# Selective state-space scan with gating, then top-2 mixture-of-experts layer

A Trainium2 kernel in raw Bass, and a series of changes to it. Each change is traced through the code, then its result is given.

The kernel runs a convolution, projections and a selective scan over four batches of 256 positions. It then normalises the rows, picks two of eight experts per token and scatters the rows by GpSimd indirect DMA into `xe_dram`, 320 slots per expert. For each expert, weights and rows are split into high and low parts (`w2hi`, `w2lo` and the like), which TensorE multiplies into PSUM. VectorE multiplies the results by the gates and adds them to the running rows that `fetch` brought from `out` into `so_far`; `send_results` scatters the sums in `eo` back to `out`. Each engine has its own instruction stream, and named semaphores with cumulative counts order every exchange between engines and DMAs.

## The inputs

The reference program's inputs, by name, type and shape:

~~~text
x: float32 [4, 256, 256]
ctx_1024: float32 [4, 256, 128]
L0_xattn_in_proj_w: float32 [256, 128]
L0_xattn_conv_w: float32 [256, 4]
L0_xattn_conv_b: float32 [256]
L0_xattn_x_proj_w: float32 [40, 256]
L0_xattn_dt_proj_w: float32 [256, 8]
L0_xattn_dt_proj_b: float32 [256]
L0_xattn_A_log: float32 [256, 16]
L0_xattn_D: float32 [256]
L0_ffn_Wg: float32 [256, 8]
L0_ffn_w1: float32 [8, 256, 1024]
L0_ffn_w2: float32 [8, 1024, 256]
~~~

## The kernel

This version passes the check below. Parts that the changes do not touch are left out, as marked.

~~~python
from contextlib import ExitStack
import numpy as np
import concourse.bass as bass
from concourse import mybir
F32 = mybir.dt.float32
F32R = mybir.dt.float32r
BF16 = mybir.dt.bfloat16
U32 = mybir.dt.uint32
ALU = mybir.AluOpType
ACT = mybir.ActivationFunctionType
AX = mybir.AxisListType
P = 128
B, L, DM = 4, 256, 256
DC = 128
DI, DS, TAPS, DR = 256, 16, 4, 8
EC = DI // P
T = B * L
TILES = T // P
BT = L // P
NE, TOPK, DFF = 8, 2, 1024
CAP = (5 * T * TOPK // NE + 3) // 4
SLOTS = NE * CAP
ET = (CAP + P - 1) // P
EROWS = [min(P, CAP - t * P) for t in range(ET)]
FC = DFF // P
KC = DM // P
ROW = DM + 2
DROPPED = 8192.0
EPS = 1e-5
CB, DSK, CONVW, ALOG = 0, 1, 2, 2 + TAPS
DTB = ALOG + DS
NCH = DTB + 1
CID, CTRI, CDST = 0, P, 2 * P
CIOTA = CDST + TILES
CBASE = CIOTA + NE
CEND = CBASE + BT * NE
NCONST = CEND + BT * NE
BC = 2 * DS
XPC = 2 * BC
WP = 4
FP = FC // WP
PAIRS = DS // 2
STEPS = B * PAIRS
DRING = 4
CASTS = 2
HRING = 3
SUMS = 2
SLOTS_DA = 2
W1_LATER = 4
EXP_SET = "natural_log_exp_and_others"
YBANK, CBANK, BBANK, WBANK, DABANK = 0, 1, 2, 3, 4
V0BANK = DABANK + 2
XBANK = [CBANK] + [BBANK] * (B - 1)
TOPAT, PLACEAT, PICKAT, SLOTAT = 2 * BT * NE, 4 * BT * NE, 6 * BT * NE, 10 * BT * NE
FAR = 8192.0
HALVED = (0, 1, 3, 9, 17) + tuple(PAIRS * b + p for b in range(1, B) for p in (0, 5)) + (28, 30, 31)
def halves(g):
    return sum(1 for n in HALVED if n <= g)
def c_bank(g):
    return WBANK if g == STEPS - 1 else CBANK
def cols(b):
    return slice(b * L, (b + 1) * L)
def tiles_range(b):
    return range(b * BT, (b + 1) * BT)
def tiles_of(b):
    return slice(b * BT, (b + 1) * BT)
def build(nc, x, ctx_t, inproj_t, xproj_t, dt_small, conv_w, chan, wg, w1, w2, consts, slot_numbers, sel,
          out):
    xe_dram = nc.dram_tensor("expert_rows", [SLOTS, ROW], F32, kind="Internal").ap()
    b_dram = nc.dram_tensor("b_rows", [B, DS, L], F32, kind="Internal").ap()
    with ExitStack() as ctx:
        def alloc(stack, name, shape, dt=F32):
            return stack.enter_context(nc.sbuf_tensor(name, shape, dt))
        def sb(name, shape, dt=F32):
            return alloc(ctx, name, shape, dt)
# ... lines 76 to 121 left out
        def sm(name, shape, dt=F32):
            return alloc(scan_mem, name, shape, dt)
# ... lines 124 to 157 left out
        so_far = sb("so_far", [P, ET, DM])
        ps = ctx.enter_context(nc.psum_tensor("ps", [P, 8, 2 * L], F32))
        y = ps[:, YBANK, :].rearrange("p (t e) -> p t e", e=DI)
        def by_chunk(bank):
            return ps[:, bank, :].rearrange("p (c t) -> p c t", c=EC)
        def places(b):
            bank = DABANK if b == B - 1 else BBANK
            return ps[:, bank, 0:BT * NE].rearrange("p (t e) -> p t e", e=NE)
        def decays(r):
            return ps[:, DABANK + 2 * r:DABANK + 2 * r + 2, :]
        s = {n: ctx.enter_context(nc.semaphore(n)) for n in (
            "ones_made ctx_in0 ctx_in inp_in dts_in xps_in x_in0 x_in small_in sel_in sel_done w1_in w2_in xe_in fill_made mean_neg xe_zeroed xe_filled "
            "cw_in ch_in cw_done const_done dtb_in skip_done opened weights_sum xe0_psum wdt_psum wdt_done cv_step cv_done conv_psum u_done "
            "xp_psum hi_done brow_done brow_out b_lo_in b_hi_in stack_done v_psum "
            "sp_abs sp_relu sp_exp sp_ln sp_d sp_t sp_w delta_done du_done a_exp a_neg "
            "z_stats z_var z_rstd z_mean z_scale zs_done zt_psum zt_done wg_psum wg_done "
            "b_psum b_done c_psum da_done half_done scan_done dbu_done first_dbu mult_half mult_done ysum_done "
            "gate_done x1_done ln_var ln_eps ln_rstd ln_neg ln_scale xn_done xt_psum xt_done lg_psum top_bias top_exp "
            "oh_done pos_psum row_done0 row_done1 rowhi_done rowlo_done gates_done slots_done scattered0 scattered1 takes_done numbers_in meta_in "
            "w1hi_done w1lo_done w2hi_done w2lo_done xet_psum xthi_done xtlo_done meta_done "
            "h_psum hthi_done htlo_done o_psum o_done r_psum last_psum so_far_set so_far_in0 so_far_in1 so_far_in2 r_done res_out x1_out dve_step").split()}
        block = ctx.enter_context(nc.Block())
        @block.sync
        def _(sp):
            sp.dma_start(ctxs[:, cols(0)], ctx_t[:, cols(0)]).then_inc(s["ctx_in0"], 16)
            sp.dma_start(xps[:], xproj_t).then_inc(s["xps_in"], 16)
            sp.dma_start(xnat[:, tiles_of(0), :], x[:, tiles_of(0), :]).then_inc(s["x_in0"], 16)
            sp.dma_start(brow[0:XPC, 0:BC], sel).then_inc(s["sel_in"], 16)
            sp.dma_start(cst[:], consts).then_inc(s["small_in"], 16)
            sp.dma_start(wgs[:], wg).then_inc(s["small_in"], 16)
            sp.dma_start(ctxs[:, L:T], ctx_t[:, L:T]).then_inc(s["ctx_in"], 16)
            sp.dma_start(xnat[:, BT:TILES, :], x[:, BT:TILES, :]).then_inc(s["x_in"], 16)
            sp.dma_start(numbers[:], slot_numbers).then_inc(s["numbers_in"], 16)
            sp.dma_start(dtb[:], dt_small[0:1, 2 * DI:3 * DI].to_broadcast([P, DI])).then_inc(s["dtb_in"], 16)
            def spread_b(b):
                sp.wait_ge(s["brow_done"], b + 1)
                sp.dma_start(b_dram[b], brow[0:DS, :]).then_inc(s["brow_out"], 16)
# ... lines 195 to 200 left out
            def x1_to_out(b):
                sp.wait_ge(s["x1_done"], b + 1)
                sp.dma_start(out[cols(b)].rearrange("(t p) d -> p t d", p=P), x1[:, tiles_of(b), :]
                             ).then_inc(s["x1_out"], 16)
            spread_b(0)
            sp.wait_ge(s["fill_made"], 1)
            sp.dma_start(xe_dram.rearrange("(t p) r -> p t r", p=P),
                         fill[:, None, :].to_broadcast([P, SLOTS // P, ROW])).then_inc(s["xe_filled"], 16)
            spread_b(1)
            spread_b(2)
# ... lines 211 to 218 left out
            def rows_in(e):
                sp.dma_start(xe[:, 0:2, :], xe_dram[e * CAP:e * CAP + 2 * P].rearrange("(t p) r -> p t r", p=P)).then_inc(s["xe_in"], 16)
                sp.dma_start(xe[0:EROWS[2], 2, :], xe_dram[e * CAP + 2 * P:(e + 1) * CAP]).then_inc(s["xe_in"], 16)
            sp.wait_ge(s["scattered0"], 16 * (B - 1) * BT * TOPK)
            rows_in(0)
            x1_to_out(3)
            def w1_load(e):
                sp.wait_ge(s["w1hi_done"], WP * e)
                sp.wait_ge(s["w1lo_done"], WP * e)
                sp.dma_start(w1raw[:], w1[e]).then_inc(s["w1_in"], 16)
            w1_load(1)
            for e in range(1, NE):
                if e == 1:
                    sp.wait_ge(s["xet_psum"], KC)
                    sp.wait_ge(s["scattered1"], 16 * BT * TOPK)
                    rows_in(1)
                    sp.dma_start(meta0[:, 0:2, :], xe_dram[0:2 * P, DM:ROW].rearrange("(t p) r -> p t r", p=P)
                                 ).then_inc(s["meta_in"], 16)
                    sp.dma_start(meta0[0:EROWS[2], 2, :], xe_dram[2 * P:CAP, DM:ROW]
                                 ).then_inc(s["meta_in"], 16)
                if e > 1:
                    sp.wait_ge(s["xet_psum"], e - 1 + KC)
# ... lines 241 to 243 left out
                    w1_load(e)
                sp.wait_ge(s["w2hi_done"], WP * e)
                sp.wait_ge(s["w2lo_done"], WP * e)
                sp.dma_start(w2raw[:], w2[e]).then_inc(s["w2_in"], 16)
            sp.wait_ge(s["x1_out"], 16 * B)
            sp.wait_ge(s["res_out"], 16 * NE * ET)
        @block.gpsimd
        def _(pool):
# ... lines 252 to 256 left out
            def z_rstd(n, tiles):
                pool.wait_ge(s["z_stats"], n)
                nc.gpsimd.tensor_scalar(vz[:, tiles], mvz[:, tiles, 1], EPS, None, ALU.add).then_inc(s["z_var"], 1)
                pool.wait_ge(s["z_var"], n)
                nc.gpsimd.tensor_tensor(rz[:, tiles], vz[:, tiles], nhalf[:, tiles], ALU.pow
# ... lines 262 to 272 left out
            pool.wait_ge(s["a_exp"], 1)
            nc.gpsimd.tensor_scalar(anegs[:], anegs[:], -1.0, None, ALU.mult).then_inc(s["a_neg"], 1)
            pool.wait_ge(s["small_in"], 32)
            z_rstd(1, tiles_of(0))
# ... lines 277 to 292 left out
            def softplus_d(b):
                pool.wait_ge(s["sp_exp"], b + 1)
                nc.gpsimd.tensor_scalar(spd, spe, 1.0, -1.0, ALU.add, ALU.add).then_inc(s["sp_d"], 1)
            def softplus_w(b):
                pool.wait_ge(s["sp_t"], b + 1)
                pool.wait_ge(s["sp_d"], b + 1)
                nc.gpsimd.tensor_tensor(spt, spt, spd, ALU.subtract).then_inc(s["sp_w"], 1)
            def softplus_delta(b):
                pool.wait_ge(s["sp_ln"], b + 1)
                pool.wait_ge(s["sp_w"], b + 1)
                nc.gpsimd.tensor_tensor(delta[:, :, cols(b)], spl, spt, ALU.add).then_inc(s["delta_done"], EC)
            def delta_u(b):
                pool.wait_ge(s["delta_done"], EC * (b + 1))
                nc.gpsimd.tensor_tensor(du[:, :, cols(b)], delta[:, :, cols(b)], u[:, :, cols(b)], ALU.mult
                                        ).then_inc(s["du_done"], 1)
            def add_x(b):
                pool.wait_ge(s["gate_done"], b + 1)
                nc.gpsimd.tensor_tensor(x1[:, tiles_of(b), :], x1[:, tiles_of(b), :], xnat[:, tiles_of(b), :], ALU.add
                                        ).then_inc(s["x1_done"], 1)
# ... lines 312 to 318 left out
            def send(j):
                b = j // BT
                pool.wait_ge(s["gates_done"], b + 1)
                pool.wait_ge(s["slots_done"], b + 1)
                pool.wait_ge(s["xn_done"], j + 1)
                for k in range(TOPK):
                    nc.gpsimd.indirect_dma_start(
                        xe_dram, bass.IndirectOffsetOnAxis(ap=sloti[:, j, k:k + 1], axis=0),
                        xrow[:, j, k, :], None, bounds_check=SLOTS - 1, oob_is_err=False
                    ).then_inc(s["scattered0"], 16)
            for j in range(1, STEPS):
                b, p = divmod(j - DRING, PAIRS)
# ... lines 331 to 346 left out
                    send(0 if p == 1 else 1)
                if b == 3 and p in (2, 3):
                    send(p)
                drive(j)
            for m in range(WP // 2):
                fs = slice(m * FP * P, (m + 1) * FP * P)
                pool.wait_ge(s["w1hi_done"], m + 1)
                nc.gpsimd.tensor_tensor(w1lo[:, :, fs], w1raw[:, :, fs], w1hi[:, :, fs].bitcast(F32),
                                        ALU.subtract).then_inc(s["w1lo_done"], 1)
            for j in tiles_range(B - 2):
                send(j)
            pool.wait_ge(s["ln_eps"], B)
            nc.gpsimd.tensor_tensor(rx[:, tiles_of(B - 1)], vx[:, tiles_of(B - 1)], nhalf[:, tiles_of(B - 1)], ALU.pow
                                    ).then_inc(s["ln_rstd"], 1)
            pool.wait_ge(s["ln_rstd"], B)
            pool.wait_ge(s["mean_neg"], 1)
            nc.gpsimd.tensor_tensor(nmx[:, tiles_of(B - 1)], pmx[:], rx[:, tiles_of(B - 1)], ALU.mult
                                    ).then_inc(s["ln_scale"], 1)
            for j in tiles_range(B - 1)[1:]:
                nc.gpsimd.tensor_scalar(xrow[:, j, 0, 0:DM], x1[:, j, :], mvx[:, j, 0:1], rx[:, j:j + 1],
                                        ALU.subtract, ALU.mult).then_inc(s["row_done1"], 1)
            nc.gpsimd.tensor_scalar(nrx[:, tiles_of(B - 1)], rx[:, tiles_of(B - 1)], -1.0, None, ALU.mult
                                    ).then_inc(s["ln_neg"], 1)
            pool.wait_ge(s["ln_neg"], B)
            pool.wait_ge(s["oh_done"], B)
            nc.gpsimd.tensor_tensor(ntop[:, tiles_of(B - 1)], top[:, tiles_of(B - 1), 0], nrx[:, tiles_of(B - 1)], ALU.mult
                                    ).then_inc(s["top_bias"], 1)
            pool.wait_ge(s["xe_in"], 32)
            pool.wait_ge(s["weights_sum"], B)
            for j in tiles_range(B - 1):
                ins = nc.gpsimd.tensor_scalar(xrow[:, j, :, DM], etop[:, j, 0:TOPK], rsum[:, j:j + 1], None, ALU.mult)
            ins.then_inc(s["gates_done"], 1)
            pool.wait_ge(s["gates_done"], B)
            pool.wait_ge(s["slots_done"], B)
            for k in range(TOPK):
                for t in range(BT):
                    j = (B - 1) * BT + t
                    if k:
                        pool.wait_ge(s["xn_done"], j + 1)
                    else:
                        pool.wait_ge(s[f"row_done{t}"], 1)
                    nc.gpsimd.indirect_dma_start(
                        xe_dram, bass.IndirectOffsetOnAxis(ap=sloti[:, j, k:k + 1], axis=0),
                        xrow[:, j, k, :], None, bounds_check=SLOTS - 1, oob_is_err=False
                    ).then_inc(s["scattered1"], 16)
            def low_w2(e, m):
                fs = slice(m * FP, (m + 1) * FP)
                pool.wait_ge(s["w2hi_done"], WP * e + m + 1)
                nc.gpsimd.tensor_tensor(w2lo[:, fs, :], w2raw[:, fs, :], w2hi[:, fs, :].bitcast(F32),
                                        ALU.subtract).then_inc(s["w2lo_done"], 1)
            def fetch(e):
                pool.wait_ge(s["meta_done"], 2 * (e + 1 if e else 2))
                if e >= 1:
                    pool.wait_ge(s["res_out"], 16 * ET * e)
                for t in range(ET):
                    nc.gpsimd.indirect_dma_start(
                        so_far[0:EROWS[t], t, :], None, out,
                        bass.IndirectOffsetOnAxis(ap=dst[0:EROWS[t], e * ET + t, :], axis=0),
                        bounds_check=T - 1, oob_is_err=False).then_inc(s[f"so_far_in{t}"], 16)
            def send_results(e):
                for t in range(ET):
                    pool.wait_ge(s["r_done"], ET * e + t + 1)
                    nc.gpsimd.indirect_dma_start(
                        out, bass.IndirectOffsetOnAxis(ap=dst[0:EROWS[t], e * ET + t, :], axis=0),
                        eo[0:EROWS[t], t, :], None, bounds_check=T - 1, oob_is_err=False
                    ).then_inc(s["res_out"], 16)
            pool.wait_ge(s["xthi_done"], KC)
            nc.gpsimd.memset(so_far[:], 0.0).then_inc(s["so_far_set"], 1)
            pool.wait_ge(s["so_far_set"], 1)
            pool.wait_ge(s["x1_out"], 16 * B)
            for e in range(NE):
                pool.wait_ge(s["w2_in"], 16 * (e + 1))
                if e == 0:
                    pool.wait_ge(s["w2lo_done"], WP // 2)
                if e == NE - 1:
                    send_results(e - 1)
                else:
                    for m in range(0 if e else WP // 2, WP):
                        low_w2(e, m)
                        if m == WP - 2 and e >= 1:
                            send_results(e - 1)
                fetch(e)
            send_results(NE - 1)
        @block.scalar
        def _(act):
            act.dma_start(inps[:], inproj_t).then_inc(s["inp_in"], 16)
            act.dma_start(ch[:], chan).then_inc(s["ch_in"], 16)
            act.dma_start(dts[:], dt_small).then_inc(s["dts_in"], 16)
            act.dma_start(cwb[:], conv_w[None, :, :].to_broadcast([P, TAPS, DI])).then_inc(s["cw_in"], 16)
            nc.scalar.preload_act_table(ACT.Silu)
            def z_silu(tiles, scaled):
                act.wait_ge(s["z_scale"], scaled)
                for j in tiles:
                    ins = nc.scalar.activation(zs[:, j, :], xnat[:, j, :], ACT.Silu,
                                               bias=nmz[:, j:j + 1], scale=rz[:, j:j + 1])
                ins.then_inc(s["zs_done"], 1)
            def u_silu(b, bank):
                act.wait_ge(s["conv_psum"], b)
                for c in range(EC):
                    nc.scalar.activation(u[:, c, cols(b)], by_chunk(bank)[:, c, :], ACT.Silu,
                                         bias=ch[:, c, CB:CB + 1]).then_inc(s["u_done"], 1)
            def hi_rows(b):
                nc.scalar.activation(stack[:, cols(b)], ps[0:XPC, XBANK[b], 0:L], ACT.Copy).then_inc(s["hi_done"], 1)
            def b_rows(b):
                act.wait_ge(s["xp_psum"], b + 1)
                if b:
                    act.wait_ge(s["brow_out"], 16 * b)
                nc.scalar.activation(brow[0:DS, :], ps[0:DS, XBANK[b], 0:L], ACT.Copy).then_inc(s["brow_done"], 1)
            def decay_exps(b, bank):
# ... lines 456 to 459 left out
                else:
                    for c in range(EC):
                        nc.scalar.activation(spe[:, c, :], ps[:, bank + c, 0:L], ACT.Abs,
                                             bias=ch[:, c, DTB:DTB + 1]).then_inc(s["sp_abs"], 1)
                act.wait_ge(s["sp_abs"], EC + b)
                nc.scalar.activation(spe, spe, ACT.Exp, scale=-1.0).then_inc(s["sp_exp"], 1)
            def logs(b):
                act.wait_ge(s["sp_exp"], b + 1)
                nc.scalar.activation(spl, spe, ACT.Ln, bias=1.0).then_inc(s["sp_ln"], 1)
            def z_turned(b):
                act.wait_ge(s["zt_psum"], b + 1)
                nc.scalar.activation(zst[:, tiles_of(b), :], ps[:, WBANK, :].rearrange("p (j d) -> p j d", j=BT),
                                     ACT.Copy).then_inc(s["zt_done"], 1)
            def b_copy(j, bank):
                act.wait_ge(s["b_psum"], j + 1)
                nc.scalar.activation(bsb[0][:, 2 * j:2 * j + 2, :], by_chunk(bank), ACT.Copy
                                     ).then_inc(s["b_done"], 1)
# ... lines 477 to 491 left out
            def x1_turned(b):
                act.wait_ge(s["xt_psum"], b + 1)
                if b:
                    act.wait_ge(s["lg_psum"], b)
                nc.scalar.activation(xnt[:], by_chunk(BBANK), ACT.Copy).then_inc(s["xt_done"], 1)
            def normalise(j):
                act.wait_ge(s["ln_scale"], j // BT + 1)
                nc.scalar.activation(xrow[:, j, :, 0:DM],
                                     x1[:, j:j + 1, :].to_broadcast([P, TOPK, DM]), ACT.Identity,
                                     bias=nmx[:, j:j + 1], scale=rx[:, j:j + 1]).then_inc(s["xn_done"], 1)
            def row_scales(b):
                act.wait_ge(s["ln_rstd"], b + 1)
# ... lines 504 to 509 left out
            def top_exp(b):
                if b < B - 1:
                    act.wait_ge(s["oh_done"], b + 1)
                    for j in range(b * BT, (b + 1) * BT):
                        ins = nc.scalar.activation(ntop[:, j:j + 1], top[:, j, 0:1], ACT.Copy, scale=nrx[:, j:j + 1])
                    ins.then_inc(s["top_bias"], 1)
                act.wait_ge(s["top_bias"], b + 1)
                for j in range(b * BT, (b + 1) * BT):
                    ins = nc.scalar.activation(etop[:, j, :], top[:, j, :], ACT.Exp, bias=ntop[:, j:j + 1],
                                               scale=rx[:, j:j + 1])
                ins.then_inc(s["top_exp"], 1)
            def weigh(b):
                act.wait_ge(s["weights_sum"], b + 1)
                act.wait_ge(s["const_done"], 1)
                for j in tiles_range(b):
                    ins = nc.scalar.activation(xrow[:, j, :, DM], etop[:, j, 0:TOPK], ACT.Copy,
                                               scale=rsum[:, j:j + 1])
                ins.then_inc(s["gates_done"], 1)
            def split_w1(e, m):
                fs = slice(m * FP * P, (m + 1) * FP * P)
                act.wait_ge(s["w1_in"], 16 * (e + 1))
                act.wait_ge(s["h_psum"], FC * e)
                nc.scalar.activation(w1hi[:, :, fs], w1raw[:, :, fs], ACT.Copy
                                     ).then_inc(s["w1hi_done"], 1)
            def split_w2(e, m):
                fs = slice(m * FP, (m + 1) * FP)
                act.wait_ge(s["w2_in"], 16 * (e + 1))
                act.wait_ge(s["o_psum"], e)
                nc.scalar.activation(w2hi[:, fs, :], w2raw[:, fs, :], ACT.Copy).then_inc(s["w2hi_done"], 1)
# ... lines 539 to 569 left out
            def silu_pieces(b, bank, tiles, scaled):
                nc.scalar.preload_act_table(ACT.Silu)
                u_silu(b, bank)
                z_silu(tiles, scaled)
                nc.scalar.preload_act_table_set(EXP_SET)
# ... lines 575 to 599 left out
                        for j in range((b - 1) * BT, b * BT):
                            normalise(j)
                    if p == (4 if b == B - 1 else 6):
                        top_exp(b - 1)
                    if p == (5 if b == B - 1 else 7):
                        weigh(b - 1)
                if b == B - 1 and p in (1, 4):
                    for m in range(WP // 2):
                        split_w1(0, m + (WP // 2 if p == 4 else 0))
                if b == B - 1 and p in (5, 6):
                    for m in range(WP // 2):
                        split_w2(0, m + (WP // 2 if p == 6 else 0))
                if p == (7, 7, 6, 2)[b]:
                    z_turned(b)
            x1_turned(B - 1)
            act.wait_ge(s["ln_scale"], B)
            for t in range(BT):
                j = (B - 1) * BT + t
                if t == 0:
                    nc.scalar.activation(xrow[:, j, 0, 0:DM], x1[:, j, :], ACT.Identity,
                                         bias=nmx[:, j:j + 1], scale=rx[:, j:j + 1]).then_inc(s["row_done0"], 1)
                act.wait_ge(s[f"row_done{t}"], 1)
                nc.scalar.activation(rowhi[:, t, :], xrow[:, j, 0, 0:DM], ACT.Copy
                                     ).then_inc(s["rowhi_done"], 1)
            top_exp(B - 1)
            def second_row(j):
                nc.scalar.activation(xrow[:, j, 1, 0:DM], x1[:, j, :], ACT.Identity,
                                     bias=nmx[:, j:j + 1], scale=rx[:, j:j + 1]).then_inc(s["xn_done"], 1)
            def rows_hi(e):
                act.wait_ge(s["xet_psum"], e + KC)
                nc.scalar.activation(xthi[:, :, bass.ds(e * CAP, CAP)], ps[:, 6:8, 0:CAP], ACT.Copy
                                     ).then_inc(s["xthi_done"], 1)
            def hidden_hi(e, f):
                act.wait_ge(s["h_psum"], e * FC + f + 1)
                nc.scalar.activation(hthi[:, f, :], ps[:, f % 4, 0:CAP], ACT.Relu).then_inc(s["hthi_done"], 1)
            def expert(e, first, last):
                for f in range(FC):
                    hidden_hi(e, f)
                    if f < WP and not first:
                        split_w2(e, f)
# ... lines 640 to 658 left out
        def _(pe):
            pe.wait_ge(s["ones_made"], 1)
            def keep_clock(n, bank):
                for _ in range(n):
                    nc.tensor.matmul(ps[:, bank, 0:P], onesf[:], onesf[:], start=True, stop=True)
            def x_proj(b, c, bank):
                return nc.tensor.matmul(ps[0:XPC, bank, 0:L], xps[:, c, :], u[:, c, cols(b)],
                                        start=(c == 0), stop=(c == EC - 1))
            def dt_bias(bank):
                for c in range(EC):
                    for t in range(BT):
                        nc.tensor.matmul(by_chunk(bank)[:, c, t * P:(t + 1) * P], dtb[:, c * P:(c + 1) * P], ident,
                                         start=(c == 0 and t == 0), stop=False, is_transpose=True,
                                         skip_group_check=True)
            def dt_part(b, k, bank):
                for c in range(EC):
                    ins = nc.tensor.matmul(by_chunk(bank)[:, c, :], wdt[:, k, c * P:(c + 1) * P],
                                           u[:, k, cols(b)], start=False, stop=(k == EC - 1),
                                           skip_group_check=True)
                return ins
            def first_dt(k):
                for c in range(EC):
                    ins = nc.tensor.matmul(ps[:, V0BANK + c, 0:L], wdt[:, k, c * P:(c + 1) * P], u[:, k, cols(0)],
                                           start=(k == 0), stop=(k == EC - 1))
                return ins
# ... lines 684 to 739 left out
            def add_zeros(n):
                for i in range(n):
                    nc.tensor.matmul(y[:, i % BT, 0:P], fill[:, 0:P], onesf[:], start=False, stop=False,
                                     skip_group_check=True)
            def turn(rows, first, last):
                for c in range(KC):
                    for t in range(BT):
# ... lines 747 to 751 left out
            def turn_x1(b):
                pe.wait_ge(s["x1_done"], b + 1)
                turn(x1[:, tiles_of(b), :], True, True).then_inc(s["xt_psum"], 1)
            def logits(b):
                pe.wait_ge(s["wg_done"], 1)
# ... lines 757 to 772 left out
            def counts(b):
                pe.wait_ge(s["oh_done"], b + 1)
                before = places(b)
                if b < B - 1:
                    counts_so_far(b)
                for k in range(TOPK):
                    last = nc.tensor.matmul(before, tri[:], oh[:, tiles_of(b), k, :], start=False, stop=False,
                                            skip_group_check=True)
                    for t in range(1, BT):
                        last = nc.tensor.matmul(before[:, t:BT, :], ones[:], oh[:, b * BT:(b + 1) * BT - t, k, :],
                                                start=False, stop=False, skip_group_check=True)
                last.then_inc(s["pos_psum"], 1)
            keep_clock(6, V0BANK)
            pe.wait_ge(s["inp_in"], 16)
# ... lines 787 to 802 left out
            def project(b, bank):
                for c in range(EC):
                    ins = x_proj(b, c, bank)
                ins.then_inc(s["xp_psum"], 1)
# ... lines 807 to 888 left out
            def place_rows(c):
                for t in range(ET):
                    nc.tensor.matmul(ps[:, 6 + c, t * P:(t + 1) * P],
                                     xe[:, t, c * P:(c + 1) * P], ident, start=(t == 0), stop=False,
                                     is_transpose=True, skip_group_check=True)
# ... lines 894 to 907 left out
            def split_mm(out_, hi_a, lo_a, hi_b, lo_b, start, stop):
                nc.tensor.matmul(out_, hi_a, hi_b, start=start, stop=False)
                nc.tensor.matmul(out_, hi_a, lo_b, start=False, stop=False)
                return nc.tensor.matmul(out_, lo_a, hi_b, start=False, stop=stop)
            def turn_rows(e):
                pe.wait_ge(s["xe_in"], 32 * (e + 1))
                for c in range(KC):
                    for t in range(ET):
                        ins = nc.tensor.transpose(ps[:, 6 + c, t * P:(t + 1) * P], xe[:, t, c * P:(c + 1) * P], ident)
                ins.then_inc(s["xet_psum"], 1)
# ... lines 918 to 926 left out
                def hidden_part(f, c):
                    fs = slice(f * P, (f + 1) * P)
                    return split_mm(ps[:, f % 4, 0:CAP], w1hi[:, c, fs], w1lo[:, c, fs],
                                    xthi[:, c, slots], xtlo[:, c, slots], c == 0, c == KC - 1)
# ... lines 931 to 967 left out
                def out_part(f, c):
                    cs = slice(c * P, (c + 1) * P)
                    return split_mm(ps[:, 4 + c, 0:CAP], w2hi[:, f, cs], w2lo[:, f, cs],
                                    hthi[:, f, :], htlo[:, f, :], f == 0, f == FC - 1)
                def last_part(f, t):
                    rows = slice(t * P, t * P + EROWS[t])
                    return split_mm(ps[0:EROWS[t], 4 + t, 0:DM], hthi[:, f, rows], htlo[:, f, rows],
                                    w2hi[:, f, :], w2lo[:, f, :], f == 0, f == FC - 1)
# ... lines 976 to 992 left out
            def take(part, t, c, last):
                return nc.tensor.matmul(ps[:, 6 + c, 0:CAP], part[:, t, c * P:(c + 1) * P], takes[:, t, :],
                                        start=False, stop=last, skip_group_check=True)
# ... lines 996 to 1013 left out
        def _(dve):
            linked = [0]
            def link(ins):
                linked[0] += 1
                ins.then_inc(s["dve_step"], 1)
                dve.wait_ge(s["dve_step"], linked[0])
            def open_slot(r):
                nc.vector.memset(decays(r).rearrange("p b (n t) -> p b n t", t=L)[:, :, :, 0:1], 0.0
                                 ).then_inc(s["scan_done"], 1)
            def z_stats(tiles):
                for j in tiles:
                    ins = nc.vector.bn_stats(stats[:, j, :], xnat[:, j, :])
                return ins
            def z_variance(tiles, ins):
                link(ins)
                for j in tiles:
                    ins = nc.vector.bn_aggr(mvz[:, j, :], stats[:, j, :])
                ins.then_inc(s["z_stats"], 1)
# ... lines 1032 to 1123 left out
            def gate_y(b):
                dve.wait_ge(s["zt_done"], b + 1)
                dve.wait_ge(s["ysum_done"], PAIRS * (b + 1))
                rows = (zst if b == B - 1 else x1)[:, tiles_of(b), :]
                nc.vector.tensor_tensor(rows, y[:], zst[:, tiles_of(b), :], ALU.mult).then_inc(s["gate_done"], 1)
            def row_stats(b):
                dve.wait_ge(s["x1_done"], b + 1)
                for j in range(b * BT, (b + 1) * BT):
                    ins = nc.vector.bn_stats(stats[:, j, :], x1[:, j, :])
                return ins
            def variance(b, ins):
                link(ins)
                for j in range(b * BT, (b + 1) * BT):
                    ins = nc.vector.bn_aggr(mvx[:, j, :], stats[:, j, :])
                ins.then_inc(s["ln_var"], 1)
            def choose(b):
# ... lines 1140 to 1142 left out
                def lg(j):
                    return ps[:, BBANK, (j % BT) * NE:(j % BT + 1) * NE]
# ... lines 1145 to 1151 left out
                nc.vector.tensor_tensor(
                    oh[:, tiles, :, :],
                    cst[:, None, None, CIOTA:CIOTA + NE].to_broadcast([P, BT, TOPK, NE]),
                    topi[:, :, 0:TOPK, None].to_broadcast([P, BT, TOPK, NE]), ALU.is_equal
                ).then_inc(s["oh_done"], 1)
            def find_key(b):
                dve.wait_ge(s["oh_done"], b + 1)
                link(nc.vector.tensor_tensor(none0[:], oh[:, tiles_of(b), 0, 0], oh[:, tiles_of(b), 1, 0], ALU.add))
                link(nc.vector.tensor_scalar(none0[:], none0[:], -FAR, FAR, ALU.mult, ALU.add))
                dve.wait_ge(s["pos_psum"], b + 1)
                at = places(b)
                link(nc.vector.tensor_tensor(key[:], at[:, :, 0], none0[:], ALU.add))
                dve.wait_ge(s["numbers_in"], 16)
                for t in range(BT):
                    nc.vector.tensor_scalar(takes[:, t, :], numbers[:], key[:, t:t + 1], None, ALU.is_equal
                                            ).then_inc(s["takes_done"], 1)
                for t in range(BT):
                    dve.wait_ge(s["rowhi_done"], t + 1)
                    nc.vector.tensor_tensor(rowlo[:, t, :], xrow[:, b * BT + t, 0, 0:DM],
                                            rowhi[:, t, :].bitcast(F32), ALU.subtract).then_inc(s["rowlo_done"], 1)
            def place(b):
                tiles = tiles_of(b)
                dve.wait_ge(s["pos_psum"], b + 1)
                at = places(b)
                link(nc.vector.tensor_tensor(over[:], at, cst[:, CEND:CEND + BT * NE].rearrange("p (t e) -> p t e", e=NE),
# ... lines 1177 to 1184 left out
                link(nc.vector.tensor_reduce(slot, picked, AX.X, ALU.add))
                nc.vector.tensor_copy(sloti[:, tiles, :], slot).then_inc(s["slots_done"], 1)
            def sum_weights(b):
                tiles = tiles_of(b)
                dve.wait_ge(s["top_exp"], b + 1)
                link(nc.vector.tensor_reduce(rsum[:, tiles], etop[:, tiles, :], AX.X, ALU.add))
                nc.vector.reciprocal(rsum[:, tiles], rsum[:, tiles]).then_inc(s["weights_sum"], 1)
            def low_w1(e, m):
                fs = slice(m * FP * P, (m + 1) * FP * P)
                dve.wait_ge(s["w1hi_done"], WP * e + m + 1)
                nc.vector.tensor_tensor(w1lo[:, :, fs], w1raw[:, :, fs], w1hi[:, :, fs].bitcast(F32),
                                        ALU.subtract).then_inc(s["w1lo_done"], 1)
            scan(0)
            lo_rows(0)
            for g in range(STEPS):
# ... lines 1200 to 1207 left out
                if b == 0:
                    if p == 1:
                        dve.wait_ge(s["wg_psum"], 1)
                        nc.vector.scalar_tensor_tensor(
                            out=wgs[:], in0=ps[:, BBANK:BBANK + 1, 0:NE].to_broadcast([P, KC, NE]), scalar=-1.0 / DM,
                            in1=wgs[:], op0=ALU.mult, op1=ALU.add).then_inc(s["wg_done"], 1)
                    if p == 1:
                        dve.wait_ge(s["x_in"], 16)
# ... lines 1216 to 1236 left out
            nc.vector.tensor_tensor(x1[:, tiles_of(last), :], zst[:, tiles_of(last), :], xnat[:, tiles_of(last), :],
                                    ALU.add).then_inc(s["x1_done"], 1)
            variance(last, row_stats(last))
            dve.wait_ge(s["ln_var"], B)
            nc.vector.tensor_scalar(vx[:, tiles_of(last)], mvx[:, tiles_of(last), 1], EPS, None, ALU.add
                                    ).then_inc(s["ln_eps"], 1)
            nc.vector.tensor_scalar(pmx[:], mvx[:, tiles_of(last), 0], -1.0, None, ALU.mult).then_inc(s["mean_neg"], 1)
            choose(last)
            find_key(last)
            place(last)
            sum_weights(last)
            def low_w2(e, m):
                fs = slice(m * FP, (m + 1) * FP)
                dve.wait_ge(s["w2hi_done"], WP * e + m + 1)
                if e or m:
                    dve.wait_ge(s["w2lo_done"], WP * e + m)
                nc.vector.tensor_tensor(w2lo[:, fs, :], w2raw[:, fs, :], w2hi[:, fs, :].bitcast(F32),
                                        ALU.subtract).then_inc(s["w2lo_done"], 1)
            def metas(e, first):
                if first:
                    dve.wait_ge(s["meta_in"], 32)
                else:
                    dve.wait_ge(s["xe_in"], 32 * (e + 1))
# ... lines 1260 to 1265 left out
            def rows_lo(e):
                slots = bass.ds(e * CAP, CAP)
                dve.wait_ge(s["xthi_done"], e + KC)
                nc.vector.tensor_tensor(xtlo[:, :, slots], ps[:, 6:8, 0:CAP], xthi[:, :, slots].bitcast(F32),
                                        ALU.subtract).then_inc(s["xtlo_done"], 1)
            def hidden_lo(e, f):
                dve.wait_ge(s["hthi_done"], e * FC + f + 1)
                nc.vector.scalar_tensor_tensor(out=htlo[:, f, :], in0=ps[:, f % 4, 0:CAP], scalar=0.0,
                                               in1=hthi[:, f, :].bitcast(F32), op0=ALU.max,
                                               op1=ALU.subtract).then_inc(s["htlo_done"], 1)
            def gated_rows(e):
                dve.wait_ge(s["r_psum"], e + 1)
                for t in range(ET):
                    dve.wait_ge(s[f"so_far_in{t}"], 16 * (e + 1))
                    rows = slice(0, EROWS[t])
                    nc.vector.scalar_tensor_tensor(
                        out=eo[rows, t, :], in0=ps[rows, 6 + t // 2, (t % 2) * DM:(t % 2 + 1) * DM],
                        scalar=gates[rows, bass.ds(e * ET + t, 1), 0], in1=so_far[rows, t, :],
                        op0=ALU.mult, op1=ALU.add).then_inc(s["r_done"], 1)
            def last_rows():
                for t in range(ET):
                    dve.wait_ge(s["last_psum"], t + 1)
                    dve.wait_ge(s[f"so_far_in{t}"], 16 * NE)
                    rows = slice(0, EROWS[t])
                    nc.vector.scalar_tensor_tensor(
                        out=eo[rows, t, :], in0=ps[rows, 4 + t, 0:DM], scalar=gates[rows, (NE - 1) * ET + t:(NE - 1) * ET + t + 1, 0],
                        in1=so_far[rows, t, :], op0=ALU.mult, op1=ALU.add).then_inc(s["r_done"], 1)
            def expert(e, first, last):
                for f in range(FC):
                    hidden_lo(e, f)
                    if first and f < WP // 2:
                        low_w2(0, f)
                    if f == (1 if last else 3) and not first:
                        gated_rows(e - 1)
                    if last and f in (3, 4, 5, 6):
                        low_w2(e, f - 3)
                if not last:
                    for m in range(FP if first else 0):
                        low_w1(1, m)
                    metas(e + 1, False)
                    if first:
                        metas(0, True)
                    rows_lo(e + 1)
                    for m in range(FP if first else 0, WP):
                        low_w1(e + 1, m)
            for c in range(KC):
                dve.wait_ge(s["xthi_done"], c + 1)
                nc.vector.tensor_tensor(xtlo[:, c, 0:CAP], ps[:, 6 + c, 0:CAP], xthi[:, c, 0:CAP].bitcast(F32),
                                        ALU.subtract).then_inc(s["xtlo_done"], 1)
            dve.wait_ge(s["w1lo_done"], WP // 2)
            for m in range(WP // 2, WP):
                low_w1(0, m)
            expert(0, True, False)
            with dve.Fori(1, NE - 1) as e:
# ... lines 1320 to 1322 left out
def kernel(x, ctx_1024, L0_xattn_in_proj_w, L0_xattn_conv_w, L0_xattn_conv_b, L0_xattn_x_proj_w,
# ... lines 1324 to 1327 left out
    def by_chunk(a):
        a = np.asarray(a)
        return a.reshape(a.shape[0] // P, P, -1).transpose(1, 0, 2)
# ... lines 1331 to 1343 left out
    consts[:, CBASE:CEND] = np.tile(CAP * np.arange(NE), BT)
    consts[:, CEND:NCONST] = np.tile(CAP * np.arange(1, NE + 1), BT)
    arrays = {
# ... lines 1347 to 1358 left out
        "sel": np.tile(np.eye(BC, dtype=np.float32), (2, 1)),
# ... lines 1360 to 1362 left out
    for name, a in arrays.items():
        a = np.ascontiguousarray(a)
        feed["in_" + name] = a
        ins[name] = nc.dram_tensor("in_" + name, a.shape, mybir.dt.from_np(a.dtype), kind="ExternalInput").ap()
    out = nc.dram_tensor("out", [T, DM], F32, kind="ExternalOutput").ap()
# ... lines 1368 to 1371 left out
~~~

## The check

Each version is built for the chip and then run in the instruction-level simulator with its race detector on. The run must end, and the outputs must be finite and agree with the reference within bounds. A version can fail by a data race (a PSUM bank conflict among them), a semaphore race, a deadlock, NaN or inf, wrong values, a read of memory that it has not written, or a refusal by the build. The simulator fills memory that was never written with NaN and refuses most reads of bytes that still belong to an earlier tile.

## Change 1, to the kernel above

~~~diff
--- before.py
+++ after.py
@@ -39,6 +39,7 @@
 XPC = 2 * BC
 WP = 4
 FP = FC // WP
+ADDED = 2
 PAIRS = DS // 2
 STEPS = B * PAIRS
 DRING = 4
@@ -398,7 +399,7 @@
                 pool.wait_ge(s["meta_done"], 2 * (e + 1 if e else 2))
                 if e >= 1:
                     pool.wait_ge(s["res_out"], 16 * ET * e)
-                for t in range(ET):
+                for t in range(ADDED if e == NE - 1 else 0, ET):
                     nc.gpsimd.indirect_dma_start(
                         so_far[0:EROWS[t], t, :], None, out,
                         bass.IndirectOffsetOnAxis(ap=dst[0:EROWS[t], e * ET + t, :], axis=0),
@@ -408,7 +409,8 @@
                     pool.wait_ge(s["r_done"], ET * e + t + 1)
                     nc.gpsimd.indirect_dma_start(
                         out, bass.IndirectOffsetOnAxis(ap=dst[0:EROWS[t], e * ET + t, :], axis=0),
-                        eo[0:EROWS[t], t, :], None, bounds_check=T - 1, oob_is_err=False
+                        eo[0:EROWS[t], t, :], None, bounds_check=T - 1, oob_is_err=False,
+                        compute_op=ALU.add if e == NE - 1 and t < ADDED else ALU.bypass
                     ).then_inc(s["res_out"], 16)
             pool.wait_ge(s["xthi_done"], KC)
             nc.gpsimd.memset(so_far[:], 0.0).then_inc(s["so_far_set"], 1)
@@ -1285,8 +1287,13 @@
             def last_rows():
                 for t in range(ET):
                     dve.wait_ge(s["last_psum"], t + 1)
+                    rows = slice(0, EROWS[t])
+                    if t < ADDED:
+                        nc.vector.tensor_scalar(
+                            eo[rows, t, :], ps[rows, 4 + t, 0:DM], gates[rows, (NE - 1) * ET + t:(NE - 1) * ET + t + 1, 0],
+                            None, ALU.mult).then_inc(s["r_done"], 1)
+                        continue
                     dve.wait_ge(s[f"so_far_in{t}"], 16 * NE)
-                    rows = slice(0, EROWS[t])
                     nc.vector.scalar_tensor_tensor(
                         out=eo[rows, t, :], in0=ps[rows, 4 + t, 0:DM], scalar=gates[rows, (NE - 1) * ET + t:(NE - 1) * ET + t + 1, 0],
                         in1=so_far[rows, t, :], op0=ALU.mult, op1=ALU.add).then_inc(s["r_done"], 1)
~~~

For the last expert's first `ADDED` tiles, this skips the fetch into `so_far`, has `last_rows` write only the gated product to `eo`, and scatters it with an accumulating DMA. Two things are to be checked: whether `send_results(NE - 2)` has finished reading each `eo` tile before `last_rows` overwrites it, and whether all earlier writes to `out` have landed before the accumulating scatters start.

`gated_rows` for expert 6 fills the three `eo` tiles and raises `r_done` to 21. Three scatters of `send_results` then read `eo` by DMA, each adding 16 to `res_out`, from 288 towards 336. GpSimd waits for 336 in `fetch` of expert 7. In the kernel VectorE learned of this through `so_far_in{t}` at 128, since each fetch is issued after that wait.

With `ADDED = 2` that fetch begins at tile 2, so `so_far_in0` and `so_far_in1` stay at 112. For tiles 0 and 1 `last_rows` waits only for `last_psum`, a count of finished matmul groups. VectorE's newest `so_far_in0` wait is the 112 in `gated_rows`, which vouches for `res_out` 288 and no more. The write to `eo[rows, t, :]` at `t` = 0 is therefore not ordered after the scatter that still reads expert 6's rows from it: a data race, and the same for `t` = 1.

The second place holds. GpSimd has waited for `x1_out` 64 and for `res_out` 336, all 21 earlier scatters, before it issues an accumulating one.

Verdict: it fails with a data race.

Result: the version failed with a data race.

~~~text
RaceCondition: Single-core race (core 0)
WRITE(eo) without proper synchronization with prior op READ(eo) that updates res_out to 304, but this WRITE only waited on res_out >= 288. The prior op is SDMA packets on SWDGE queue 0 (qPoolDynamic) engines 0,1,2,3,4,5,6,7,8,9,10,11,12,13,14,15 (#55 on engine 0).
Prior Instruction I-688 :  PL DMACopy out=[dt.float32@out_set:[[256, 1024], [1, 256]]] in=[dt.float32@eo_set:[[768, 128], [1, 256]], dt.uint32@dst_set+18:[[24, 128], [1, 1]], R[Pool_val_1023_686]] queue=qPoolDynamic mode=Copy oob_is_err=False cce_op=AluOpType.bypass single_packet=False ant_dge_precooked=False  update:S[res_out]+=16
[cut]
~~~

## Change 2, to the kernel above

~~~diff
--- before.py
+++ after.py
@@ -418,13 +418,11 @@
                 pool.wait_ge(s["w2_in"], 16 * (e + 1))
                 if e == 0:
                     pool.wait_ge(s["w2lo_done"], WP // 2)
-                if e == NE - 1:
-                    send_results(e - 1)
-                else:
-                    for m in range(0 if e else WP // 2, WP):
-                        low_w2(e, m)
-                        if m == WP - 2 and e >= 1:
-                            send_results(e - 1)
+                pieces = range(0 if e else WP // 2, WP // 2 if e == NE - 1 else WP)
+                for m in pieces:
+                    low_w2(e, m)
+                    if m == min(pieces[-1], WP - 2) and e >= 1:
+                        send_results(e - 1)
                 fetch(e)
             send_results(NE - 1)
         @block.scalar
~~~

This makes GpSimd compute `w2lo` pieces 0 and 1 for the last expert before it sends the previous expert's results, and leaves VectorE's `expert` as it was. Two things are to be checked: whether every last-expert piece of `w2lo` has a single writer across `low_w2` on both engines, and whether each `w2lo_done` count that is waited for implies that its piece is complete.

For the last expert `pieces` is `range(0, 2)`, so GpSimd runs `low_w2` for pieces 0 and 1, writing `w2lo[:, 0:2, :]` and `w2lo[:, 2:4, :]`. VectorE's `expert` still has `if last and f in (3, 4, 5, 6):` with `low_w2(e, f - 3)`, which writes pieces 0, 1, 2 and 3. Pieces 0 and 1 have two writers.

The waits do not put them in order. `w2lo_done` is 28 after expert 6. GpSimd's `low_w2` for piece 0 waits only for `w2hi_done` 29. VectorE's piece 0 waits for `w2hi_done` 29 and `w2lo_done` 28, a count already reached without GpSimd's new write. One ScalarE increment thus releases both engines onto the same bytes, with no wait between them: a data race on `w2lo`.

The counts fail as well. Six increments now follow 28 where there are four pieces, so 30 can mean that piece 0 was written twice while piece 1 is unfinished. The double write of piece 0 is met first, because it needs no count above 28.

Verdict: it fails with a data race.

Result: the version failed with a data race.

~~~text
RaceCondition: Single-core race (core 0)
WRITE(w2lo) without proper synchronization with prior op WRITE(w2lo) which is Pool instruction #166, but this WRITE is only synchronized with Pool instructions through #162.
Prior Instruction I-686 :  PL TensorTensor wait:S[w2hi_done]>=29 out=[dt.float32r@w2lo_set:[[2048, 128], [1, 512]]] in=[dt.float32@w2raw_set:[[2048, 128], [1, 512]], dt.float32@w2hi_set:[[2048, 128], [1, 512]]] op=AluOpType.subtract  update:S[w2lo_done]++1
Current Instruction I-3310 : DVE TensorTensor wait:S[w2lo_done]>=28 out=[dt.float32r@w2lo_set:[[2048, 128], [1, 512]]] in=[dt.float32@w2raw_set:[[2048, 128], [1, 512]], dt.float32@w2hi_set:[[2048, 128], [1, 512]]] op=AluOpType.subtract  update:S[w2lo_done]++1
~~~

## Change 3, to the kernel above

~~~diff
--- before.py
+++ after.py
@@ -39,6 +39,7 @@
 XPC = 2 * BC
 WP = 4
 FP = FC // WP
+ADDED = 2
 PAIRS = DS // 2
 STEPS = B * PAIRS
 DRING = 4
@@ -398,17 +399,19 @@
                 pool.wait_ge(s["meta_done"], 2 * (e + 1 if e else 2))
                 if e >= 1:
                     pool.wait_ge(s["res_out"], 16 * ET * e)
-                for t in range(ET):
+                for t in range(ADDED if e == NE - 1 else 0, ET):
                     nc.gpsimd.indirect_dma_start(
                         so_far[0:EROWS[t], t, :], None, out,
                         bass.IndirectOffsetOnAxis(ap=dst[0:EROWS[t], e * ET + t, :], axis=0),
                         bounds_check=T - 1, oob_is_err=False).then_inc(s[f"so_far_in{t}"], 16)
             def send_results(e):
                 for t in range(ET):
+                    added = e == NE - 1 and t < ADDED
                     pool.wait_ge(s["r_done"], ET * e + t + 1)
                     nc.gpsimd.indirect_dma_start(
                         out, bass.IndirectOffsetOnAxis(ap=dst[0:EROWS[t], e * ET + t, :], axis=0),
-                        eo[0:EROWS[t], t, :], None, bounds_check=T - 1, oob_is_err=False
+                        (so_far if added else eo)[0:EROWS[t], t, :], None, bounds_check=T - 1, oob_is_err=False,
+                        compute_op=ALU.add if added else ALU.bypass
                     ).then_inc(s["res_out"], 16)
             pool.wait_ge(s["xthi_done"], KC)
             nc.gpsimd.memset(so_far[:], 0.0).then_inc(s["so_far_set"], 1)
@@ -1285,8 +1288,13 @@
             def last_rows():
                 for t in range(ET):
                     dve.wait_ge(s["last_psum"], t + 1)
+                    rows = slice(0, EROWS[t])
+                    if t < ADDED:
+                        nc.vector.tensor_scalar(
+                            so_far[rows, t, :], ps[rows, 4 + t, 0:DM], gates[rows, (NE - 1) * ET + t:(NE - 1) * ET + t + 1, 0],
+                            None, ALU.mult).then_inc(s["r_done"], 1)
+                        continue
                     dve.wait_ge(s[f"so_far_in{t}"], 16 * NE)
-                    rows = slice(0, EROWS[t])
                     nc.vector.scalar_tensor_tensor(
                         out=eo[rows, t, :], in0=ps[rows, 4 + t, 0:DM], scalar=gates[rows, (NE - 1) * ET + t:(NE - 1) * ET + t + 1, 0],
                         in1=so_far[rows, t, :], op0=ALU.mult, op1=ALU.add).then_inc(s["r_done"], 1)
~~~

For the last expert's first `ADDED` tiles, this skips the fetch, has `last_rows` write the gated product into `so_far`, and scatters `so_far` into `out` with an accumulating DMA. Two things are to be checked: whether every earlier fetch into and read of those `so_far` tiles is finished before `last_rows` overwrites them, and whether all earlier writes to `out` have landed before the accumulating scatters start.

`fetch` for expert 6 brings `so_far_in0` and `so_far_in1` to 112, and `gated_rows` on VectorE waits for `16 * (e + 1)`, which is 112, before it reads those tiles. The last fetch runs over `range(2, 3)`, so nothing refills tiles 0 and 1. `last_rows` writes them later in VectorE's program, behind its wait for `last_psum`, which TensorE raises only after it has waited for `htlo_done` 64, an increment of a VectorE instruction that comes after that read. Its increments take `r_done` from 21 to 22 and 23, the counts that `send_results` waits for before it reads `so_far`. Tile 2 keeps its wait for `so_far_in2` at 128, eight fetches, which also places its `eo` write after `res_out` 336.

GpSimd waits for `x1_out` 64 before the expert loop, and for `res_out` 336 in the last `fetch`. That is 16 for each of the 21 earlier scatters, and the Trainium skill's page "DMA: Bandwidth & Descriptors" says the full count means that the data has landed. `send_results` follows in GpSimd's program, so each accumulating scatter starts from rows of `out` that the earlier scatters have finished. A token picks two different experts, so the scatters of one expert name each row of `out` at most once and do not meet each other. The page also allows accumulation from GpSimd's queue.

Verdict: it passes the check.

Result: the version passed the check.

## Change 4, on top of change 3

~~~diff
--- before.py
+++ after.py
@@ -410,8 +410,8 @@
                     pool.wait_ge(s["r_done"], ET * e + t + 1)
                     nc.gpsimd.indirect_dma_start(
                         out, bass.IndirectOffsetOnAxis(ap=dst[0:EROWS[t], e * ET + t, :], axis=0),
-                        (so_far if added else eo)[0:EROWS[t], t, :], None, bounds_check=T - 1, oob_is_err=False,
-                        compute_op=ALU.add if added else ALU.bypass
+                        eo[0:EROWS[t], t, :], None, bounds_check=T - 1, oob_is_err=False,
+                        compute_op=ALU.add if e == NE - 1 and t < ADDED else ALU.bypass
                     ).then_inc(s["res_out"], 16)
             pool.wait_ge(s["xthi_done"], KC)
             nc.gpsimd.memset(so_far[:], 0.0).then_inc(s["so_far_set"], 1)
~~~

This makes `send_results` take `eo` as the source of every scatter, still accumulating for the last expert's first `ADDED` tiles, and leaves `last_rows` as it was. Two things are to be checked: whether `eo` holds the last expert's gated product for those tiles when they are scattered, and whether the `r_done` count waited for covers the write of the buffer that the scatter reads.

In `last_rows` the branch `if t < ADDED:` writes the gated product of tiles 0 and 1 to `so_far[rows, t, :]` and then takes `continue`. Only tile 2 reaches the write to `eo`. The last write to `eo` tiles 0 and 1 is therefore the one in `gated_rows` for expert 6, which stores gate times result plus `so_far`, the whole running rows of expert 6's tokens. The scatter now reads `eo[0:EROWS[t], t, :]` for every `t`, with `compute_op` `ALU.add` for those two tiles and the indices in `dst` columns 21 and 22. Expert 7's tokens in these two tiles thus receive expert 6's running rows on top of their own, and never their own product.

The scatter of tile 0 waits for `r_done` 22, which `last_rows` raises on its write to `so_far`. The count that covered `eo` tile 0 was 19. Both writes precede the scatter, so no access races, but 22 vouches for a buffer that the scatter does not read. Up to 256 slots of the last expert add foreign rows into `out`, and the values are wrong.

Verdict: it gives wrong values.

Result: the version gave wrong values.

~~~text
output 0 (4, 256, 256): relative error 4.984e-01 (under 2e-2 is asked for); farthest at (3, 28, 13): -22.467506408691406 for -0.1399863362312317
~~~

## Change 5, to the kernel above

~~~diff
--- before.py
+++ after.py
@@ -1295,10 +1295,10 @@
                     hidden_lo(e, f)
                     if first and f < WP // 2:
                         low_w2(0, f)
-                    if f == (1 if last else 3) and not first:
+                    if f == 3 and not first:
                         gated_rows(e - 1)
-                    if last and f in (3, 4, 5, 6):
-                        low_w2(e, f - 3)
+                    if last and f in (5, 6):
+                        low_w2(e, WP // 2 + f - 5)
                 if not last:
                     for m in range(FP if first else 0):
                         low_w1(1, m)
~~~

This moves the last expert's `gated_rows` call on VectorE from `f == 1` to `f == 3` and has VectorE compute only `w2lo` pieces 2 and 3, at `f` 5 and 6. Two things are to be checked: whether some engine computes last-expert pieces 0 and 1 so that the `w2lo_done` waits are met, and whether the later `gated_rows` still lets every waiter on `r_done` proceed.

GpSimd gives experts 1 to 6 four `low_w2` pieces each, and expert 0's four are shared, so `w2lo_done` is 28 when the last expert begins. There GpSimd takes the branch `if e == NE - 1:`, which calls only `send_results(e - 1)`. VectorE now calls `low_w2` for pieces 2 and 3 alone. Nobody computes pieces 0 and 1.

VectorE's piece 2, at `f == 5`, waits for `WP * e + m`, which is 30. The only increments still to come are those of pieces 2 and 3, and both stand at or behind this wait in VectorE's own stream. The count stays at 28 and VectorE waits for itself.

The moved `gated_rows` does no harm: at `f == 3` it still precedes that wait and raises `r_done` to 21, so `send_results` for expert 6 goes on. The next one needs 22 from `last_rows`, behind VectorE's wait, so GpSimd stops and SP never sees `res_out` 384. Pieces 0 and 1 would also keep expert 6's values, but the deadlock comes before any finished output.

Verdict: it deadlocks.

Result: the version deadlocked.

~~~text
DeadlockException: Deadlock detected!
simulate(): machine quiescent with 7 timeline(s) still parked — deadlock:
  Core 0: DVE waits for an instruction of its own.
  The program has branches, so an instruction said to be still to come may never run.
  Core 0: DVE is stuck at I-3310 (TensorTensor, kernel.py:1253): w2lo_done (Sem202) is 28 and must be >= 30. DVE I-3310 (TensorTensor, kernel.py:1253) would add 1, but DVE is stuck at it; 1 more instruction would add to it.
  Core 0: PE is stuck at I-2515 (EventSemaphore, just before kernel.py:909): w2lo_done (Sem202) is 28 and must be >= 29. DVE I-3310 (TensorTensor, kernel.py:1253) would add 1, but DVE is stuck at it; 1 more instruction would add to it.
[cut]
~~~
